# A change to a kernel

A Trainium2 kernel in raw Bass. Each change is traced through the code before it is run; then its result is given, and at the end why.

## The inputs

From the reference program:

~~~python
kernel_name = 'mk_conv_attn_hybrid_d2_conv_nhwc128_65abf6'
~~~

The reference program's inputs, by name, type and shape:

~~~text
x: float32 [16, 56, 56, 128]
L0_conv_w_qkv: float32 [128, 384]
L0_conv_pos_emb: float32 [13, 13]
L0_conv_w_out: float32 [128, 128]
L0_conv_b_out: float32 [128]
L1_attn_W: float32 [384, 128]
L1_attn_b: float32 [384]
L1_ffn_W: float32 [128, 128]
L1_ffn_V: float32 [128, 128]
L1_ffn_gamma: float32 [128]
L1_ffn_beta: float32 [128]
~~~

## The kernel

This version passes the check below. Parts that the changes do not touch are left out, as marked.

~~~python
from contextlib import ExitStack
import concourse.bass as bass
from concourse import mybir
F32 = mybir.dt.float32
ALU = mybir.AluOpType
ACT = mybir.ActivationFunctionType
AX = mybir.AxisListType
B, H, W, C = 16, 56, 56, 128
T = H * W
WS, DISP = 7, 3
HEADS, HD = 4, 32
WIN = WS * WS
NWR = H // WS
NWC = W // WS
ROWTOK = WS * W
NU = B * NWR
WPAD = 64
GROUP = 4
GN_EPS, LN_EPS, BN_EPS, DEN_EPS = 1e-5, 1e-5, 1e-5, 1e-6
CH = 112
NTILE = 4
SEGP = 128
SEGS = 28
STEPS = T // SEGS
COLS = B * SEGS
HALF = COLS // 2
SQ = 32
QUADS = C // SQ
NB = COLS // SQ
SF = SQ + 1
WARM = 12
AGREE = 5e-7
def at_least(eng, sem, value):
    if not isinstance(value, int) or value > 0:
        eng.wait_ge(sem, value)
def pipeline(step, first, last, unroll, following, join, prepare):
    for n in range(first, last):
        def other():
            if n in prepare or n >= join:
                next(following)
        step(n, n % unroll, other)
    for _ in following:
        pass
def apart(eng, passed):
    eng.sem_inc(passed, 1)
# ... lines 46 to 52 stand in the diff
    def sb(name, shape, stack=top):
        return stack.enter_context(nc.sbuf_tensor("k_" + name, shape, F32))
    psum = top.enter_context(nc.psum_tensor("k_psum", [128, 8 * 512], F32))
    bank = [psum[:, i * 512:(i + 1) * 512] for i in range(8)]
    ident = sb("ident", [128, 128])
    ones = sb("ones", [128, 128])
    exponent = sb("exponent", [128, B])
    gram = sb("gram", [128, C + 1])
    flag = top.enter_context(nc.sbuf_tensor("k_flag", [1, 1], mybir.dt.int32))
    signals = {label: top.enter_context(nc.semaphore(f"sc_{label}")) for label in SCAN_SIGNALS}
    ffn = Recurrence(nc, top, t2, ident, ones, exponent, gram, bank)
    with ExitStack() as ctx:
# ... lines 65 to 71 stand in the diff
            ffn.compare(block, bank, signals["final_out"], flag, agree)
        again = nc.values_load(flag[0:1, 0:1], min_val=0, max_val=1)
        with nc.If(again > 0):
            with nc.Fori(0, SEGS - 1):
                hand_over(nc, ffn.start, ffn.final)
                clear(nc, signals)
# ... lines 78 to 84 stand in the diff
        def sb(name, shape):
            return local.enter_context(nc.sbuf_tensor("wa_" + name, shape, F32))
        def sem(name):
            return ctx.enter_context(nc.semaphore(name))
        S = 4
        XS = 16
        AHEAD = 15
        STATS = 11
        PAIRS = NWC // 2
        EDGE = WS - DISP
        LANES = WPAD + WIN
        wqkv = sb("wqkv", [128, 3 * C])
        wout = sb("wout", [128, C])
        bout = sb("bout", [CH, C])
# ... lines 99 to 105 stand in the diff
        grouped = sb("grouped", [128, 2, 3])
        variance = sb("variance", [128, 2, 2])
        rstd = sb("rstd", [128, 2, 1])
        shift = sb("shift", [128, 2, 1])
        xn = sb("xn", [128, S, NWC, WPAD])
# ... lines 111 to 131 stand in the diff
        group_in, ones_set = sem("wa_group_in"), sem("wa_ones_set")
        bias_set, exponent_set = sem("wa_bias_set"), sem("wa_exponent_set")
        x_loaded = [sem(f"wa_x_loaded{i}") for i in range(XS)]
# ... lines 135 to 144 left out
        q_out, k_out = sem("wa_q_out"), sem("wa_k_out")
        v_ready, v_half_out, v_out = sem("wa_v_ready"), sem("wa_v_half_out"), sem("wa_v_out")
        scored, biased, peaked = sem("wa_scored"), sem("wa_biased"), sem("wa_peaked")
        lowered, raised, totalled, inverted = sem("wa_lowered"), sem("wa_raised"), sem("wa_totalled"), sem("wa_inverted")
        weighted = sem("wa_weighted")
        p_turned, p_out = sem("wa_p_turned"), sem("wa_p_out")
        attended, o_out = sem("wa_attended"), sem("wa_o_out")
        projected, summed = sem("wa_projected"), sem("wa_summed")
        x_kept = sem("wa_x_kept")
        def tiles_in(k):
            return slice(0, NTILE - 1) if k % 2 == 0 else slice(NTILE - 1, WS)
        def place(wr):
            if wr == NWR - 1:
                last = H - WS + 2
                return [(0, 2, last * W, 0, CH), (2, 1, (H - 1) * W, 0, W), (2, 1, 0, W, CH), (3, 1, W, 0, CH)]
            return [(0, NTILE - 1, (wr * WS + DISP) * W, 0, CH)] if wr % 2 == 0 else [(0, NTILE, (wr * WS + DISP - 1) * W, 0, CH)]
        STORES = {wr: len(place(wr)) for wr in range(NWR)}
        def stores_before(n, k):
            wr = k % NWR
# ... lines 164 to 172 stand in the diff
            def _(sp):
                def load_channels(n, k):
                    if not inside(n, NU):
                        return
                    at_least(sp, normed, n - XS + 1)
                    sp.dma_start(xT[:, k % XS], x_cm[:, bass.ds(n, 1), :].rearrange("p o t -> p (o t)")).then_inc(x_loaded[k % XS], 16)
                def load_tokens(n, k):
# ... lines 180 to 183 left out
                    sp.dma_start(xw[:, k % S, 0:tiles.stop - tiles.start, :], x_tok[n // 2, :, tiles, :]).then_inc(t_loaded[k % S], 16)
                def store(n, k):
                    if not inside(n, NU):
                        return
                    sp.wait_ge(summed, n + 1)
                    wr, k = k % NWR, k % S
                    for t, tiles, token, p, q in place(wr):
                        dst = x1[n // NWR, token:token + tiles * (q - p), :].rearrange("(a p) c -> p a c", p=q - p)
                        sp.dma_start(dst, y[p:q, k, t:t + tiles, :]).then_inc(stored[k], 16)
                for n in range(0, NWR, 2):
                    load_channels(n, n)
                sp.dma_start(shift_mask[:, :, :].rearrange("p a b -> p (a b)"), shift_mask_d).then_inc(late_consts, 16)
                sp.dma_start(position[:, :], position_d).then_inc(late_consts, 16)
                sp.dma_start(wout[:, :], w_out).then_inc(late_consts, 16)
                sp.dma_start(bout[:, :], bass.AP(b_out.tensor, 0, [[0, CH], [1, C]])).then_inc(late_consts, 16)
                def step(n, k, other):
# ... lines 200 to 206 stand in the diff
                        sp.wait_ge(stored[k], stores_before(NWR * (image + 1), k))
                pipeline(step, **run, following=linear["sync"](sp, await_image), join=JOIN - 3, prepare=(1 - AHEAD, 2 - AHEAD))
            @block.tensor
            def _(pe):
# ... lines 211 to 217 stand in the diff
                    m = (n + 2) // NWR
                    if m == 0:
                        pe.wait_ge(group_in, 16)
                        keep_warm(6)
                    pe.wait_ge(spread_out, (m + 1) * 2)
                    if inside(n, NU):
                        pe.wait_ge(q_out, n + 1)
                    nc.tensor.matmul(b_group, group[:, :], spread[:, ((k + 2) // NWR) % 2, :], start=True, stop=True).then_inc(group_ready, 1)
                    if m == 0:
                        keep_warm(10)
                def queries(n, k):
                    if inside(n, NU):
                        at_least(pe, q_out, n)
                        if k % NWR == NWR - 1 and inside(n + 1, NU):
                            pe.wait_ge(group_out, (n + 1) // NWR + 1)
                        nc.tensor.matmul(b_q[:, 0:ROWTOK], wqkv[:, 0:C], xn[:, k % S, :, 0:WIN], start=True, stop=True).then_inc(q_ready, 1)
# ... lines 234 to 240 stand in the diff
                        nc.tensor.matmul(b_k[:, 0:ROWTOK], wqkv[:, C:2 * C], xn[:, k % S, :, 0:WIN], start=True, stop=True).then_inc(k_ready, 1)
                def values(n, k):
                    if not inside(n, NU):
                        return
                    at_least(pe, v_out, n)
                    for p in range(PAIRS):
                        mm = nc.tensor.matmul(b_v[0:LANES, p * C:(p + 1) * C], xn[:, k % S, 2 * p:2 * p + 2, :].rearrange("p w c -> p (w c)")[:, 0:LANES],
                                              wqkv[:, 2 * C:3 * C], start=True, stop=True)
                    mm.then_inc(v_ready, 1)
                def scores(n, k):
                    if not inside(n, NU):
                        return
                    if n == 0:
                        pe.wait_ge(dve_blank, 1)
# ... lines 255 to 275 stand in the diff
                    for p in range(2):
# ... lines 277 to 283 stand in the diff
                    if not inside(n, NU):
# ... lines 285 to 297 stand in the diff
                def project(n, k):
                    if not inside(n, NU):
# ... lines 300 to 327 stand in the diff
                nc.vector.memset(b_s[:, :, :], 0.0).then_inc(dve_blank, 1)
                nc.vector.memset(ones[:, :], 1.0).then_inc(ones_set, 1)
                def set_bias(n):
# ... lines 331 to 340 stand in the diff
                    if not inside(n, NU):
                        return
                    dve.wait_ge(x_loaded[k % XS], (n // XS + 1) * 16)
                    at_least(dve, aggregated, (n - NWR) // NWR)
                    nc.vector.bn_stats(stats[:, (k // NWR) % 2, k % NWR, :], xT[:, k % XS, :]).then_inc(measured, 1)
                def aggregate(n, k):
                    if k % NWR != NWR - 3 or not inside(n + 3, NU):
                        return
                    m, i = (n + 3) // NWR, ((k + 3) // NWR) % 2
                    at_least(dve, group_ready, (n + 3 - NWR) // NWR)
                    dve.wait_ge(measured, (m + 1) * NWR)
# ... lines 352 to 355 left out
                    nc.vector.scalar_tensor_tensor(spread[:, i, 2:3], spread[:, i, 1:2], spread[:, i, 1:2], spread[:, i, 2:3],
                                                   ALU.mult, ALU.add).then_inc(spread_out, 1)
                def group_variance(n, k):
# ... lines 359 to 368 left out
                    nc.vector.tensor_scalar(variance[:, i, 1:2], variance[:, i, 0:1], 0.0, GN_EPS, ALU.max, ALU.add).then_inc(var_kept, 1)
                def add_up(n, k):
                    if inside(n, NU):
                        dve.wait_ge(raised, n + 1)
                        nc.vector.tensor_reduce(total[:, k % S, :], softmax_view(prob, k % S), AX.X, ALU.add).then_inc(totalled, 1)
# ... lines 374 to 378 left out
                def residual(n, k):
                    if not inside(n, NU):
                        return
                    dve.wait_ge(projected, n + 1)
                    dve.wait_ge(x_kept, n + 1)
# ... lines 384 to 391 stand in the diff
                    if n == 0:
                        dve.wait_ge(pool_blank, 2)
                    dve.wait_ge(v_half_out, n + 1)
                    at_least(dve, attended, (n - S + 1) * 2)
                    for par in range(2):
                        src = b_v[par * WPAD:par * WPAD + WIN, :].rearrange("p (w a b c) -> p w a b c", w=PAIRS, a=2, b=2)[:, :, :, 1 - par, :]
                        to = (1 - par) * WPAD
                        last = nc.vector.tensor_copy(vb[to:to + WIN, k % S, :, par, :, 1 - par, :], src)
                    last.then_inc(v_out, 1)
                def add_bias(n, k):
                    if not inside(n, NU):
# ... lines 403 to 411 stand in the diff
                        dve.wait_ge(biased, n + 1)
                        nc.vector.tensor_reduce(peak[:, k % S, :], softmax_view(prob, k % S), AX.X, ALU.max).then_inc(peaked, 1)
                def step(n, k, other):
# ... lines 415 to 421 stand in the diff
                    if n == -1:
                        for later in range(NWR, STATS):
# ... lines 424 to 427 left out
                    add_bias(n, k)
                    find_peak(n, k)
# ... lines 430 to 455 stand in the diff
                        at_least(act, scored, n - S + 1)
                        nc.scalar.activation(qT[:, k % S, :], b_q[:, 0:ROWTOK], ACT.Copy, scale=float(HD) ** -0.5).then_inc(q_out, 1)
                def values_out(n, k):
                    if not inside(n, NU):
                        return
                    if n == 0:
                        act.wait_ge(pool_blank, 2)
                    act.wait_ge(v_ready, n + 1)
                    at_least(act, attended, (n - S + 1) * 2)
                    for par in range(2):
                        rows_ = slice(par * WPAD, par * WPAD + WIN)
                        src = b_v[rows_, :].rearrange("p (w a b c) -> p w a b c", w=PAIRS, a=2, b=2)[:, :, :, par, :]
                        last = nc.scalar.activation(vb[rows_, k % S, :, par, :, par, :], src, ACT.Copy)
                    last.then_inc(v_half_out, 1)
                def exps(n, k):
                    if inside(n, NU):
                        act.wait_ge(lowered, n + 1)
                        nc.scalar.activation(softmax_view(prob, k % S), softmax_view(prob, k % S), ACT.Exp).then_inc(raised, 1)
                def probabilities_out(n, k, h):
                    if inside(n, NU):
                        act.wait_ge(p_turned, n * 2 + h + 1)
                        at_least(act, attended, (n - S) * 2 + h + 1)
                        nc.scalar.activation(pT[:, k % S, h].rearrange("p a b c -> p (a b c)"), b_pt[:, 0:4 * LANES], ACT.Copy).then_inc(p_out, 1)
                def attended_out(n, k):
                    if not inside(n, NU):
# ... lines 481 to 496 stand in the diff
                        other()
                    exps(n - 1, k - 1)
                    if n < JOIN:
                        other()
                pipeline(step, **run, following=linear["scalar"](act), join=JOIN, prepare=(23, 24))
            @block.gpsimd
            def _(pool):
# ... lines 504 to 510 stand in the diff
                        return
                    m, i = (n + 1) // NWR, ((k + 1) // NWR) % 2
                    pool.wait_ge(var_kept, m + 1)
                    at_least(pool, normed, n + 1 - NWR)
# ... lines 515 to 540 left out
                def keep_tokens(n, k):
                    if not inside(n, NU):
                        return
                    count = tiles_in(k).stop - tiles_in(k).start
# ... lines 545 to 565 left out
def linear_attention(nc, ctx, x1, t2, attn_wt, attn_b, masks_d, ident, ones, exponent, gram, bank,
                     ffn, signals, ffn_data):
    if True:
        def sb(name, shape):
            return ctx.enter_context(nc.sbuf_tensor("la_" + name, shape, F32))
        def sem(name):
            return ctx.enter_context(nc.semaphore(name))
        E = C + 1
        P = 128
        UNITS = B * T // (2 * P)
        CHUNKS = 2 * UNITS
        S = 4
        XS = 8
        AHEAD = 7
        ROWS = UNITS + AHEAD
        raw = sb("raw", [128, 3 * C])
        bias = sb("bias", [128, 3 * C])
        fold = sb("fold", [128, 3 * C])
# ... lines 584 to 586 left out
        masks = sb("masks", [P, 2, P])
# ... lines 588 to 598 left out
        kt = sb("kt", [P, S, 2, C])
        state = sb("state", [128, S, E])
        den = sb("den", [P, 2, 1])
# ... lines 602 to 608 stand in the diff
        stored = [sem(f"la_stored{i}") for i in range(XS)]
        measured, aggregated = sem("la_measured"), sem("la_aggregated")
# ... lines 611 to 613 left out
        v_ready, v_out = sem("la_v_ready"), sem("la_v_out")
        a_ready, a_out = sem("la_a_ready"), sem("la_a_out")
        k_turned, k_out = sem("la_k_turned"), sem("la_k_out")
        kv_ready, kept = sem("la_kv_ready"), sem("la_kept")
# ... lines 618 to 624 left out
        def table_rows(c):
            first, block = c * P, SQ * STEPS
# ... lines 627 to 643 left out
        if True:
            def sync(sp, await_image):
# ... lines 646 to 650 left out
                def load(n):
                    if not inside(n, UNITS):
                        return
                    last = (n * 2 * P + 2 * P - 1) // T
# ... lines 655 to 658 left out
                def store(n):
                    if not inside(n, UNITS):
                        return
                    sp.wait_ge(tabled, n + 1)
                    for a in range(2):
                        sp.dma_start(table_rows(2 * n + a), tn[:, n % XS, a]).then_inc(stored[n % XS], 16)
# ... lines 665 to 667 left out
                for n in steps:
# ... lines 669 to 672 left out
                    for g, (units, at, pace) in enumerate(zip(EARLY, EARLY_AT, EARLY_PACE)):
                        if n == at:
                            stored_through(units)
                        if at <= n < at + pace * len(warm_pairs) and (n - at) % pace == 0:
                            ffn.load_early(sp, ffn.tiles, signals, *warm_pairs[(n - at) // pace], slice(*EARLY_BLOCKS[g:g + 2]))
                    yield
                stored_through(UNITS)
                for j in range(len(WARM_PLAN)):
# ... lines 681 to 687 stand in the diff
                def turn_tokens(n):
                    if not inside(n, UNITS):
                        return
                    if n == 0:
                        pe.wait_ge(*released["u"])
                    pe.wait_ge(normed, n + 1)
                    at_least(pe, u_out, n)
                    for a in range(2):
                        mm = nc.tensor.transpose(b_u[:, a * P:(a + 1) * P], u[:, n % S, a, :], ident[:, :])
                    mm.then_inc(u_turned, 1)
                def queries_and_keys(n):
                    if not inside(n, UNITS):
                        return
                    if n == 0:
                        pe.wait_ge(*released["qk"])
                    at_least(pe, qk_out, n)
                    for j in range(2):
                        mm = nc.tensor.matmul(b_qk[:, j * 2 * P:(j + 1) * 2 * P], wt[:, j * C:(j + 1) * C], uT[:, n % S, :],
                                              start=True, stop=True)
                    mm.then_inc(qk_ready, 1)
                def values(n):
                    if not inside(n, UNITS):
                        return
                    if n == 0:
                        pe.wait_ge(*released["v"])
                    pe.wait_ge(u_out, n + 1)
                    at_least(pe, v_out, n)
                    for a in range(2):
                        mm = nc.tensor.matmul(b_v[:, a * C:(a + 1) * C], uT[:, n % S, a * P:(a + 1) * P],
                                              wt[:, 2 * C:3 * C], start=True, stop=True)
                    mm.then_inc(v_ready, 1)
# ... lines 719 to 724 stand in the diff
                        mm = nc.tensor.transpose(b_kt[:, a * C:(a + 1) * C], fqk[:, n % S, 1, a * P:(a + 1) * P], ident[:, :])
                    mm.then_inc(k_turned, 1)
                def scores(n):
                    if not inside(n, UNITS):
                        return
                    if n == 0:
                        pe.wait_ge(*released["at"])
                    pe.wait_ge(qk_out, n + 1)
                    at_least(pe, a_out, n)
                    for a in range(2):
                        c = slice(a * P, (a + 1) * P)
                        mm = nc.tensor.matmul(b_at[:, c], fqk[:, n % S, 1, c], fqk[:, n % S, 0, c], start=True, stop=True)
                    mm.then_inc(a_ready, 1)
                def outer(n, a):
# ... lines 739 to 747 left out
                    part = slice(64, P) if splits(c) else slice(0, P)
# ... lines 749 to 799 left out
            def scalar(act):
# ... lines 801 to 823 left out
                def keys_out(n):
                    if not inside(n, UNITS):
                        return
                    act.wait_ge(k_turned, n + 1)
                    at_least(act, kv_ready, outers(2 * (n - S) + 2))
                    nc.scalar.activation(kt[:, n % S].rearrange("p a b -> p (a b)"), b_kt[:, 0:2 * C], ACT.Copy).then_inc(k_out, 1)
# ... lines 830 to 836 left out
                def scale_tokens(n):
# ... lines 838 to 843 left out
                    for a in range(1 if n == UNITS - 1 else 2):
                        last = nc.scalar.activation(quads(u2[:, n % S, a, 0:C]), tn[:, n % XS, a, :, 0:SQ], ACT.Copy, scale=rstd[:, row, 2 + a:3 + a])
# ... lines 846 to 856 left out
            def gpsimd(pool):
# ... lines 858 to 860 left out
                def statistics(n):
# ... lines 862 to 866 left out
                    nc.gpsimd.tensor_scalar(spread[:, used], mv[:, n % S].rearrange("p l a m -> p (l a) m")[:, used, 1], LN_EPS, None,
                                            ALU.add).then_inc(spread_out, 1)
# ... lines 869 to 873 left out
                def remember(n):
                    if inside(n, UNITS):
                        pool.wait_ge(rooted, n + AHEAD + 1)
                        nc.gpsimd.tensor_copy(tn[:, n % XS, :, :, SQ], rstd[:, (n + AHEAD) % S, 2:4].unsqueeze(2).broadcast_to([P, 2, QUADS])).then_inc(tabled, 1)
                for n in steps:
                    statistics(n + 3)
                    remember(n + 3 - AHEAD)
                    if n == EARLY_AT[-1] + 6:
                        for j in range(2):
                            ffn.scale_early(pool, ffn.tiles, signals, j)
# ... lines 884 to 890 stand in the diff
                nc.vector.memset(plus_one[:, :], 1.0)
                nc.vector.memset(ve[:, :, :, C:E], 1.0)
# ... lines 893 to 901 left out
                dve.wait_ge(summed_out, 1)
                link(nc.vector.tensor_tensor(fold[:, :], bias[:, :], fold[:, :], ALU.subtract))
                nc.vector.scalar_tensor_tensor(wt[:, :], fold[:, :], 1.0 / C, raw[:, :], ALU.mult, ALU.add).then_inc(folded, 1)
                yield
                def normalise(n):
# ... lines 907 to 910 left out
                    for a in range(2):
                        if n < S:
                            last = nc.vector.scalar_tensor_tensor(u[:, n % S, a, :], xc[:, n % XS, a, :], mv[:, n % S, 0, a, 0:1],
                                                                  rstd[:, n % S, a:a + 1].broadcast_to([P, C]), ALU.subtract, ALU.mult)
                        else:
                            last = nc.vector.tensor_scalar(u[:, n % S, a, :], xc[:, n % XS, a, :], mv[:, n % S, 0, a, 0:1],
# ... lines 917 to 970 left out
                def attend(n):
                    if inside(n, UNITS):
                        dve.wait_ge(den_inv, n + 1)
                        at_least(dve, stored[n % XS], stores_through(n % XS, n))
                        at_least(dve, scaled, n - XS + 1)
                        held = quotient_bank(n)
                        for a in range(2):
                            last = nc.vector.scalar_tensor_tensor(tn[:, n % XS, a, :, 0:SQ], quads(held[:, a * E:a * E + C]), rden[:, a, :],
                                                                  quads(xc[:, n % XS, a, :]), ALU.mult, ALU.add)
                        last.then_inc(attended, 1)
# ... lines 981 to 1000 left out
        return dict(sync=sync, tensor=tensor, vector=vector, scalar=scalar, gpsimd=gpsimd, summed_out=summed_out)
class Recurrence:
    def __init__(self, nc, ctx, t2, ident, ones, exponent, gram, bank):
        def sem(name):
            return ctx.enter_context(nc.semaphore("sc_" + name))
        self.nc, self.t2 = nc, t2
        self.ident, self.ones, self.exponent, self.gram, self.bank = ident, ones, exponent, gram, bank
# ... lines 1008 to 1011 left out
    def allocate(self, ctx):
        nc = self.nc
        def sb(name, shape):
            return ctx.enter_context(nc.sbuf_tensor("sc_" + name, shape, F32))
# ... lines 1016 to 1030 left out
    def load_weights(self, sp, ffn_w, ffn_wt, ffn_vt, gamma, beta):
        sp.dma_start(self.w[:, :], ffn_w).then_inc(self.consts, 16)
        sp.dma_start(self.wT[:, :], ffn_wt).then_inc(self.consts, 16)
        sp.dma_start(self.vT[:, :], ffn_vt).then_inc(self.consts, 16)
        sp.dma_start(self.gb[:, 0:1], gamma.rearrange("(p a) -> p a", a=1)).then_inc(self.consts, 16)
# ... lines 1036 to 1042 stand in the diff
        s = WARM_PLAN[j][0] + i
        sp.dma_start(tiles["tb"][:, j, i:i + 2, blocks, :], self.t2[:, s:s + 2, blocks, :]).then_inc(signals[f"loaded{j}"], 16)
    def load_late(self, sp, tiles, signals, j):
        s, size, _ = WARM_PLAN[j]
        blocks = slice(EARLY_BLOCKS[-1], NB)
        sp.dma_start(tiles["tb"][:, j, 0:size, blocks, :], self.t2[:, s:s + size, blocks, :]).then_inc(signals[f"loaded{j}"], 16)
    def scale_tile(self, tiles, j, blocks, tile, slot):
        s, size, _ = tile
        count = blocks.stop - blocks.start
        return self.nc.gpsimd.tensor_tensor(tiles["ub"][:, slot, 0:size, blocks, :], tiles["tb"][:, j % 4, 0:size, blocks, 0:SQ],
# ... lines 1053 to 1071 left out
    def normalise_weights(self, block):
        nc, cols, bank, gram = self.nc, self.cols, self.bank, self.gram
        E = C + 1
        lowered, spread, var, root, scale = (cols[:, i:i + 1] for i in range(5))
        counts = {}
        @block.vector
        def _(dve):
# ... lines 1079 to 1141 left out
WARM_PLAN = [(STEPS - WARM, 2, False), (STEPS - WARM + 2, 4, False), (STEPS - WARM + 6, 6, False)]
# ... lines 1143 to 1158 left out
def scan(nc, block, t2, out, plan, ffn, signals, ident, bank):
# ... lines 1160 to 1165 left out
    u_made, u_turned, w_done, y_turned, summed, pool_summed, handed, final_out = (
        signals[label] for label in ("u_made", "u_turned", "w_done", "y_turned", "summed", "pool_summed", "handed", "final_out"))
    b_state = [[bank[2 * h + i] for i in range(2)] for h in range(2)]
    b_y = bank[4:6]
# ... lines 1170 to 1193 left out
        def store(j):
            s, size, _ = plan[j]
            sp.wait_ge(summed, vector_sums(j + 1))
            at_least(sp, pool_summed, pool_sums(j + 1))
            sp.dma_start(out[:, s:s + size, :, :].rearrange("p s b r -> p s (b r)"), ob[:, slot(j), 0:size, :]).then_inc(stored[slot(j)], 16)
# ... lines 1199 to 1222 left out
        def residual(j):
            if not inside(j, TILES) or not by_pool(j):
                return
            pool.wait_ge(y_turned, steps_to[j] + by_pool(j) - WARMED)
            size = by_pool(j)
            kept = ob[:, slot(j), 0:size, :].rearrange("p s (b r) -> p s b r", b=NB)
            nc.gpsimd.tensor_tensor(kept, kept, tb[:, j % 4, 0:size, :, 0:SQ], ALU.add).then_inc(pool_summed, 1)
# ... lines 1230 to 1256 left out
    def _(dve):
# ... lines 1258 to 1283 left out
        def residual(t):
            if not inside(t, NT) or t < WARMED:
                return
            j, i = where[t]
            if i < by_pool(j):
                return
            dve.wait_ge(y_turned, t - WARMED + 1)
            nc.vector.tensor_tensor(ob[:, slot(j), i, :].rearrange("p (b r) -> p b r", b=NB),
                                    b_y[t % 2][:, 0:COLS].rearrange("p (b r) -> p b r", r=SQ),
                                    tb[:, j % 4, i, :, 0:SQ], ALU.add).then_inc(summed, 1)
# ... lines 1294 to 1304 left out
    def _(act):
        act.wait_ge(ffn.ready, 2)
        for t in range(NT):
            for h in range(2):
                act.wait_ge(v_done[h], t + 1)
                at_least(act, y_turned, t - Y_STEPS - WARMED + 1)
                if t + 1 == WARMED:
                    begins = start[:, half(h)].rearrange("p (b c) -> p b c", c=SEGS)
                    ends = b_state[h][t % 2][:, 0:HALF].rearrange("p (b c) -> p b c", c=SEGS)
                    nc.scalar.activation(begins[:, :, 1:SEGS], ends[:, :, 0:SEGS - 1], ACT.Sigmoid, bias=ffn.shift_bn).then_inc(y_made[h], 1)
                else:
# ... lines 1316 to 1322 stand in the diff
    lane = np.arange(128)
    r, c = np.arange(WIN) // WS, np.arange(WIN) % WS
    far = f(-1e30)
    upper = np.where((r[:, None] >= WS - DISP) != (r[None] >= WS - DISP), far, f(0))
    left = np.where((c[:, None] >= WS - DISP) != (c[None] >= WS - DISP), far, f(0))
    shift_mask = np.zeros((128, 2, NWC, WIN), f)
    for start in (0, WPAD):
        shift_mask[start:start + WIN, 1] += upper[:, None]
        shift_mask[start:start + WIN, :, NWC - 1] += left[:, None]
    pairs = np.zeros((128, 2, NWC // 2, WIN), f)
    pairs[0:WPAD] = shift_mask[0:WPAD, :, 0::2]
    pairs[WPAD:] = shift_mask[WPAD:, :, 1::2]
# ... lines 1335 to 1343 stand in the diff
    blocks = np.roll(rolled, -DISP, 2).reshape(NU, WS, NWC, WS, C)
    x_cm = blocks.transpose(4, 0, 2, 1, 3).reshape(C, NU, ROWTOK)
    x_tok = rolled.reshape(NU // 2, WS, CH, C).transpose(0, 2, 1, 3)
    at = np.arange(WIN)
    r, c = at // WS, at % WS
    table = pos_emb[r[None] - r[:, None] + WS - 1, c[None] - c[:, None] + WS - 1]
    position = np.zeros((128, WIN), np.float32)
    position[0:WIN] = table
    position[WPAD:WPAD + WIN] = table
    return dict(x_cm=np.ascontiguousarray(x_cm), x_tok=np.ascontiguousarray(x_tok), position=position)
# ... lines 1354 to 1373 left out
~~~

## The check

Each version is built for the chip and then run in the instruction-level simulator with its race detector on. The run must end, and the outputs must be finite and agree with the reference within bounds. A version can fail by a data race, a semaphore race, a deadlock, NaN or inf, wrong values, a read of memory that it has not written, or a refusal by the build. The simulator fills memory that was never written with NaN and refuses most reads of bytes that still belong to an earlier tile.

## Change 1, to the kernel above

~~~diff
--- before.py
+++ after.py
@@ -46,7 +46,7 @@
 def inside(n, count):
     return not isinstance(n, int) or 0 <= n < count
 def build(nc, x_cm, x_tok, w_qkv, bias_d, w_out, b_out, attn_wt, attn_b, ffn_w, ffn_wt, ffn_vt, gamma, beta,
-          ident_d, shift_mask_d, masks_d, group_d, own_d, out, agree=AGREE):
+          ident_d, shift_mask_d, masks_d, group_d, out, agree=AGREE):
     x1 = nc.dram_tensor("x1", (B, T, C), F32, kind="Internal").ap()
     t2 = nc.dram_tensor("t2", (C, STEPS, NB, SF), F32, kind="Internal").ap()
     top = ExitStack()
@@ -65,7 +65,7 @@
         linear = linear_attention(nc, ctx, x1, t2, attn_wt, attn_b, masks_d, ident, ones, exponent, gram, bank,
                                   ffn, signals, (ffn_w, ffn_wt, ffn_vt, gamma, beta))
         with nc.Block() as block:
-            window_attention(nc, x_cm, x_tok, x1, w_qkv, w_out, b_out, shift_mask_d, bias_d, ident_d, group_d, own_d,
+            window_attention(nc, x_cm, x_tok, x1, w_qkv, w_out, b_out, shift_mask_d, bias_d, ident_d, group_d,
                              ident, ones, exponent, psum, bank, ctx, block, linear, ffn)
             ffn.normalise_weights(block)
             scan(nc, block, t2, out, FULL_PLAN, ffn, signals, ident, bank)
@@ -78,7 +78,7 @@
                 with nc.Block() as block:
                     scan(nc, block, t2, out, MAIN_PLAN, ffn, signals, ident, bank)
     top.close()
-def window_attention(nc, x_cm, x_tok, x1, w_qkv, w_out, b_out, shift_mask_d, position_d, ident_d, group_d, own_d,
+def window_attention(nc, x_cm, x_tok, x1, w_qkv, w_out, b_out, shift_mask_d, position_d, ident_d, group_d,
                      ident, ones, exponent, psum, bank, ctx, block, linear, ffn):
     local = ExitStack()
     if True:
@@ -99,7 +99,7 @@
         group = sb("group", [128, 128])
         position = sb("position", [128, WIN])
         shift_mask = sb("shift_mask", [128, 2 * PAIRS, WIN])
-        bias = sb("bias", [128, 2, PAIRS, 2, WIN])
+        bias = sb("bias", [128, 2, PAIRS, WIN])
         xT = sb("xT", [128, XS, ROWTOK])
         stats = sb("stats", [128, 2, NWR, 6])
         spread = sb("spread", [128, 2, 3])
@@ -111,21 +111,24 @@
         xw = sb("xw", [CH, S, NTILE, C])
         xb = sb("xb", [CH, S, NTILE, C])
         qT = sb("qT", [128, S, ROWTOK])
-        kb = sb("kb", [128, S, 2, ROWTOK])
-        own = sb("own", [128, 2])
+        kT = sb("kT", [128, S, ROWTOK])
         spare = sb("spare", [1, 1])
-        prob = sb("prob", [128, S, 2, PAIRS, 2, WPAD])
+        prob = sb("prob", [128, S, PAIRS, HEADS, WPAD])
         peak = sb("peak", [128, S, PAIRS * HEADS])
         total = sb("total", [128, S, PAIRS * HEADS])
         inv = sb("inv", [128, S, PAIRS * HEADS])
         vb = sb("vb", [128, S, PAIRS, 2, 2, 2, HD])
         pT = sb("pT", [128, S, 2, 2, 2, LANES])
-        oT = sb("oT", [128, S // 2, 2 * WS, W])
+        oT = sb("oT", [128, S // 2, 2 * WS, W + DISP])
         y = sb("y", [CH, S, NTILE, C])
         local.close()
         ffn.allocate(ctx)
-        b_q, b_k, b_v, _, _, b_pt, b_ot, b_y = bank
-        b_s = psum[:, 3 * 512:5 * 512].rearrange("p (a b) -> p a b", a=2)
+        b_q, b_k, b_v, _, _, _, _, b_pt = bank
+        b_heads = psum[:, 3 * 512:7 * 512].rearrange("p (a b) -> p a b", a=HEADS)
+        SCORED = PAIRS * WIN
+        b_s = b_heads[:, :, 0:SCORED]
+        b_ot = b_heads[:, 0:2, SCORED:SCORED + ROWTOK // 2]
+        b_y = b_heads[:, 2:4, SCORED:SCORED + 2 * C]
         b_group = b_q[:, ROWTOK + 8:ROWTOK + 11]
         first_consts, late_consts, dve_blank, pool_blank = (sem("wa_first_consts"), sem("wa_late_consts"), sem("wa_dve_blank"),
                                                             sem("wa_pool_blank"))
@@ -164,9 +167,9 @@
             per_image = sum(STORES[i] for i in range(wr % S, NWR, S))
             return 16 * (n // NWR * per_image + (STORES[wr - S] if wr >= S else 0))
         def softmax_view(tile, k):
-            return tile[:, k].rearrange("p a b c d -> p (a b c) d")[:, :, 0:WIN]
-        run = dict(first=-AHEAD, last=NU + 6, unroll=XS)
-        JOIN = NU - 3
+            return tile[:, k].rearrange("p a b c -> p (a b) c")[:, :, 0:WIN]
+        run = dict(first=-AHEAD, last=NU + 7, unroll=XS)
+        JOIN = NU - 2
         FILL = 4
         if True:
             @block.sync
@@ -200,7 +203,7 @@
                     if not isinstance(n, int) or n + AHEAD >= NWR:
                         load_channels(n + AHEAD, k + AHEAD)
                     load_tokens(n + 2, k + 2)
-                    store(n - 5, k - 5)
+                    store(n - 6, k - 6)
                     other()
                 def await_image(image):
                     for k in range(S):
@@ -211,7 +214,7 @@
                 pe.wait_ge(ones_set, 1)
                 def keep_warm(count):
                     for _ in range(count):
-                        nc.tensor.matmul(b_y[:, 0:C], ones[:, :], ones[:, :], start=True, stop=True)
+                        nc.tensor.matmul(b_pt[:, 0:C], ones[:, :], ones[:, :], start=True, stop=True)
                 def group_moments(n, k):
                     if k % NWR != NWR - 2 or not inside(n + 2, NU):
                         return
@@ -234,7 +237,7 @@
                 def keys(n, k):
                     if inside(n, NU):
                         if n == 0:
-                            pe.wait_ge(first_consts, 48)
+                            pe.wait_ge(first_consts, 32)
                             pe.wait_ge(pool_blank, 1)
                         pe.wait_ge(normed, n + 1)
                         at_least(pe, k_out, n)
@@ -255,21 +258,25 @@
                     pe.wait_ge(q_out, n + 1)
                     pe.wait_ge(k_out, n + 1)
                     at_least(pe, biased, n)
+                    at_least(pe, o_out, n - 3)
+                    at_least(pe, summed, n - 4)
                     apart(pe, pe_passed)
                     for w in range(NWC):
-                        c = w * WIN
+                        tokens = slice(w * WIN, (w + 1) * WIN)
                         part = slice(WPAD * (w % 2), WPAD * (w % 2) + WIN)
-                        for hp in range(2):
-                            heads = slice(2 * HD * hp, 2 * HD * hp + 2 * HD)
-                            mm = nc.tensor.matmul(b_s[part, hp, w // 2 * 2 * WIN:(w // 2 + 1) * 2 * WIN],
-                                                  qT[heads, k % S, c:c + WIN], kb[heads, k % S, :, c:c + WIN], start=True, stop=True)
+                        for head in range(HEADS):
+                            rows_ = slice(HD * head, HD * (head + 1))
+                            mm = nc.tensor.matmul(b_s[part, head, w // 2 * WIN:(w // 2 + 1) * WIN],
+                                                  qT[rows_, k % S, tokens], kT[rows_, k % S, tokens], start=True, stop=True,
+                                                  tile_position=(HD * head, WPAD * (w % 2)))
                     mm.then_inc(scored, 1)
                 def turn_probabilities(n, k, h):
                     if not inside(n, NU):
                         return
                     if n == 0:
-                        pe.wait_ge(first_consts, 48)
+                        pe.wait_ge(first_consts, 32)
                         pe.wait_ge(pool_blank, 3)
+                        pe.wait_ge(linear["summed_out"], 1)
                     if h == 0:
                         pe.wait_ge(weighted, n + 1)
                     at_least(pe, p_out, n * 2 + h)
@@ -277,7 +284,7 @@
                         for hp in range(2):
                             q = p * 2 + hp
                             mm = nc.tensor.transpose(b_pt[:, q * LANES:(q + 1) * LANES],
-                                                     prob[0:LANES, k % S, hp, 2 * h + p].rearrange("p j c -> p (j c)"),
+                                                     prob[0:LANES, k % S, 2 * h + p, 2 * hp:2 * hp + 2].rearrange("p j c -> p (j c)"),
                                                      ident[0:LANES, 0:LANES])
                     mm.then_inc(p_turned, 1)
                 def attend(n, k, h):
@@ -285,13 +292,13 @@
                         return
                     if h == 0:
                         pe.wait_ge(v_out, n + 1)
+                        pe.wait_ge(biased, min(n + 4, NU))
                         at_least(pe, o_out, n)
                     pe.wait_ge(p_out, n * 2 + h + 1)
                     for w in range(4):
                         for hp in range(2):
-                            c = (h * 4 + w) * WIN
                             i = WPAD * (w % 2)
-                            mm = nc.tensor.matmul(b_ot[64 * hp:64 * hp + 64, c:c + WIN],
+                            mm = nc.tensor.matmul(b_ot[64 * hp:64 * hp + 64, h, w * WIN:(w + 1) * WIN],
                                                   vb[:, k % S, h * 2 + w // 2, w % 2, hp].rearrange("p a b -> p (a b)"),
                                                   pT[:, k % S, h, w // 2, hp, i:i + WIN], start=True, stop=True)
                     mm.then_inc(attended, 1)
@@ -300,28 +307,28 @@
                         return
                     if n == 0:
                         pe.wait_ge(late_consts, 64)
-                        pe.wait_ge(linear["summed_out"], 1)
                     pe.wait_ge(o_out, n + 1)
+                    pe.wait_ge(biased, min(n + 5, NU))
                     at_least(pe, summed, n)
                     tiles = tiles_in(k)
                     for i, t in enumerate(range(tiles.start, tiles.stop)):
-                        ot = oT[:, k // 2 % 2, 2 * t:2 * t + 2, :].rearrange("p a b -> p (a b)")
-                        mm = nc.tensor.matmul(b_y[0:CH, i * C:(i + 1) * C], ot, wout[:, :], start=True, stop=True)
+                        ot = oT[:, k // 2 % 2, 2 * t:2 * t + 2, 0:W]
+                        mm = nc.tensor.matmul(b_y[0:CH, i // 2, i % 2 * C:(i % 2 + 1) * C], ot, wout[:, :], start=True, stop=True)
                     mm.then_inc(projected, 1)
                 def step(n, k, other):
                     queries(n, k)
+                    attend(n - 4, k - 4, 0)
+                    attend(n - 4, k - 4, 1)
                     turn_probabilities(n - 3, k - 3, 0)
-                    project(n - 4, k - 4)
+                    project(n - 5, k - 5)
                     values(n, k)
                     group_moments(n, k)
                     turn_probabilities(n - 3, k - 3, 1)
                     scores(n, k)
-                    attend(n - 3, k - 3, 0)
-                    attend(n - 3, k - 3, 1)
                     keys(n + 1, k + 1)
                     other()
-                released = dict(u=(q_out, NU), qk=(k_out, NU), v=(v_out, NU), at=(biased, NU), kv=(p_out, 2 * NU),
-                                num=(o_out, NU), gram=(summed, NU))
+                released = dict(u=(q_out, NU), qk=(k_out, NU), v=(v_out, NU), at=(p_out, 2 * NU), kt=(o_out, NU), kv=(o_out, NU),
+                                num=(summed, NU), gram=(summed, NU))
                 pipeline(step, **run, following=linear["tensor"](pe, released), join=JOIN, prepare=(2, 24))
             @block.vector
             def _(dve):
@@ -331,10 +338,8 @@
                     if n != 0:
                         return
                     dve.wait_ge(late_consts, 64)
-                    for slot in range(2):
-                        last = nc.vector.tensor_tensor(bias[:, :, :, slot, :].rearrange("p a b c -> p (a b) c"), shift_mask[:, :, :],
-                                                       position[:, :].unsqueeze(1).broadcast_to([128, 2 * PAIRS, WIN]), ALU.add)
-                    last.then_inc(bias_set, 1)
+                    nc.vector.tensor_tensor(bias[:, :, :, :].rearrange("p a b c -> p (a b) c"), shift_mask[:, :, :],
+                                            position[:, :].unsqueeze(1).broadcast_to([128, 2 * PAIRS, WIN]), ALU.add).then_inc(bias_set, 1)
                     dve.wait_ge(bias_set, 1)
                     dve.wait_ge(dve_blank, 1)
                 def measure(n, k):
@@ -384,8 +389,13 @@
                     at_least(dve, stored[k % S], stores_before(n, k))
                     count = tiles_in(k).stop - tiles_in(k).start
                     k %= S
-                    nc.vector.tensor_tensor(y[:, k, 0:count].rearrange("p a b -> p (a b)"), b_y[0:CH, 0:count * C],
-                                            xb[:, k, 0:count].rearrange("p a b -> p (a b)"), ALU.add).then_inc(summed, 1)
+                    if count == NTILE:
+                        kept = y[:, k].rearrange("p (a b) c -> p a (b c)", a=2)
+                        nc.vector.tensor_tensor(kept, b_y[0:CH], xb[:, k].rearrange("p (a b) c -> p a (b c)", a=2), ALU.add).then_inc(summed, 1)
+                    else:
+                        nc.vector.tensor_tensor(y[:, k, 0:2].rearrange("p a b -> p (a b)"), b_y[0:CH, 0],
+                                                xb[:, k, 0:2].rearrange("p a b -> p (a b)"), ALU.add)
+                        nc.vector.tensor_tensor(y[:, k, 2], b_y[0:CH, 1, 0:C], xb[:, k, 2], ALU.add).then_inc(summed, 1)
                 def values_out(n, k):
                     if not inside(n, NU):
                         return
@@ -403,9 +413,9 @@
                         return
                     dve.wait_ge(scored, n + 1)
                     at_least(dve, p_turned, (n - S + 1) * 2)
-                    nc.vector.tensor_tensor(prob[:, k % S].rearrange("p a b c d -> p a (b c) d")[:, :, :, 0:WIN],
-                                            b_s[:, :, 0:ROWTOK].rearrange("p a (b c) -> p a b c", c=WIN),
-                                            bias[:, int(k % NWR == NWR - 1)].rearrange("p a b c -> p (a b) c").unsqueeze(1).broadcast_to([128, 2, 2 * PAIRS, WIN]),
+                    nc.vector.tensor_tensor(prob[:, k % S].rearrange("p a b c -> p b a c")[:, :, :, 0:WIN],
+                                            b_s.rearrange("p a (b c) -> p a b c", c=WIN),
+                                            bias[:, int(k % NWR == NWR - 1)].unsqueeze(1).broadcast_to([128, HEADS, PAIRS, WIN]),
                                             ALU.add).then_inc(biased, 1)
                 def find_peak(n, k):
                     if inside(n, NU):
@@ -415,7 +425,7 @@
                     aggregate(n, k)
                     add_up(n - 2, k - 2)
                     invert(n - 2, k - 2)
-                    residual(n - 4, k - 4)
+                    residual(n - 5, k - 5)
                     if not NWR <= n + STATS < STATS:
                         measure(n + STATS, k + STATS)
                     group_variance(n, k)
@@ -430,26 +440,23 @@
                     if n >= FILL:
                         values_out(n, k)
                     other()
-                pipeline(step, **run, following=linear["vector"](dve), join=JOIN, prepare=(3, 20))
+                pipeline(step, **run, following=linear["vector"](dve), join=JOIN, prepare=(2, 20))
             @block.scalar
             def _(act):
                 for n in range(1, NWR, 2):
                     nc.scalar.dma_start(xT[:, n], x_cm[:, n, :]).then_inc(x_loaded[n], 16)
                 nc.scalar.dma_start(group[:, :], group_d).then_inc(group_in, 16)
                 nc.scalar.dma_start(wqkv[:, :], w_qkv).then_inc(first_consts, 16)
-                nc.scalar.dma_start(own[:, :], own_d).then_inc(first_consts, 16)
                 nc.scalar.dma_start(ident[:, :], ident_d).then_inc(first_consts, 16)
                 act.wait_ge(exponent_set, 1)
                 nc.scalar.activation(spare[:, :], exponent[0:1, 0:1], ACT.Exp)
-                act.wait_ge(first_consts, 48)
+                act.wait_ge(first_consts, 32)
                 def keys_out(n, k):
                     if not inside(n, NU):
                         return
                     act.wait_ge(k_ready, n + 1)
                     at_least(act, scored, n - S + 1)
-                    for slot in range(2):
-                        last = nc.scalar.activation(kb[:, k % S, slot, :], b_k[:, 0:ROWTOK], ACT.Identity, scale=own[:, slot:slot + 1])
-                    last.then_inc(k_out, 1)
+                    nc.scalar.activation(kT[:, k % S, :], b_k[:, 0:ROWTOK], ACT.Copy).then_inc(k_out, 1)
                 def queries_out(n, k):
                     if inside(n, NU):
                         act.wait_ge(q_ready, n + 1)
@@ -481,16 +488,17 @@
                         return
                     act.wait_ge(attended, n * 2 + 2)
                     at_least(act, projected, n - S + 1 + (k + 1) % 2)
-                    src = b_ot[:, 0:ROWTOK].rearrange("p (w r c) -> p w r c", w=NWC, r=WS)
                     dst = oT[:, k // 2 % 2, k % 2 * WS:k % 2 * WS + WS]
-                    nc.scalar.activation(dst[:, :, DISP:W - EDGE].rearrange("p r (w c) -> p w r c", c=WS), src[:, 0:NWC - 1], ACT.Copy)
-                    nc.scalar.activation(dst[:, :, W - EDGE:W], src[:, NWC - 1, :, 0:EDGE], ACT.Copy)
-                    nc.scalar.activation(dst[:, :, 0:DISP], src[:, NWC - 1, :, EDGE:WS], ACT.Copy).then_inc(o_out, 1)
+                    for h in range(2):
+                        src = b_ot[:, h].rearrange("p (w r c) -> p w r c", w=NWC // 2, r=WS)
+                        first = DISP + h * W // 2
+                        nc.scalar.activation(dst[:, :, first:first + W // 2].rearrange("p r (w c) -> p w r c", c=WS), src, ACT.Copy)
+                    nc.scalar.activation(dst[:, :, 0:DISP], src[:, NWC // 2 - 1, :, EDGE:WS], ACT.Copy).then_inc(o_out, 1)
                 def step(n, k, other):
+                    keys_out(n, k)
+                    queries_out(n, k)
                     attended_out(n - 4, k - 4)
-                    keys_out(n, k)
                     probabilities_out(n - 3, k - 3, 0)
-                    queries_out(n, k)
                     values_out(n, k)
                     probabilities_out(n - 3, k - 3, 1)
                     if n >= JOIN:
@@ -504,7 +512,7 @@
                 nc.gpsimd.memset(exponent[:, :], -0.5).then_inc(exponent_set, 1)
                 nc.gpsimd.memset(xn[:, :, :, WIN:WPAD], 0.0).then_inc(pool_blank, 1)
                 nc.gpsimd.memset(vb[:, :, :, :, :, :, :], 0.0).then_inc(pool_blank, 1)
-                nc.gpsimd.memset(prob[:, :, :, :, :, WIN:WPAD].rearrange("p k h a b c -> p (k h a b) c"), 0.0).then_inc(pool_blank, 1)
+                nc.gpsimd.memset(prob[:, :, :, :, WIN:WPAD].rearrange("p k a b c -> p (k a b) c"), 0.0).then_inc(pool_blank, 1)
                 pool.wait_ge(exponent_set, 1)
                 def root(n, k):
                     if k % NWR != NWR - 1 or not inside(n + 1, NU):
@@ -602,7 +610,7 @@
         rden = sb("rden", [P, 2, 1])
         tn = sb("tn", [P, XS, 2, QUADS, SF])
         u2 = sb("u2", [P, S, 2, E])
-        b_u, b_qk, b_v, b_at, b_kt, b_kv, b_num, b_gram = bank
+        b_u, b_qk, b_v, b_kt, b_kv, b_num, b_gram, b_at = bank
         consts, prep, summed, summed_out = sem("la_consts"), sem("la_prep"), sem("la_summed"), sem("la_summed_out")
         folded = sem("la_folded")
         loaded = [sem(f"la_loaded{i}") for i in range(XS)]
@@ -681,7 +689,7 @@
                     ffn.load_late(sp, ffn.tiles, signals, j)
             def tensor(pe, released):
                 pe.wait_ge(consts, 48)
-                nc.tensor.matmul(b_gram[:, 0:3 * C], ones[:, :], raw[:, :], start=True, stop=True).then_inc(summed, 1)
+                nc.tensor.matmul(b_at[:, 0:3 * C], ones[:, :], raw[:, :], start=True, stop=True).then_inc(summed, 1)
                 yield
                 pe.wait_ge(folded, 1)
                 yield
@@ -719,6 +727,8 @@
                 def turn_keys(n):
                     if not inside(n, UNITS):
                         return
+                    if n == 0:
+                        pe.wait_ge(*released["kt"])
                     pe.wait_ge(qk_out, n + 1)
                     at_least(pe, k_out, n)
                     for a in range(2):
@@ -884,7 +894,7 @@
                     yield
             def vector(dve):
                 dve.wait_ge(summed, 1)
-                nc.vector.tensor_copy(fold[:, :], b_gram[:, 0:3 * C]).then_inc(summed_out, 1)
+                nc.vector.tensor_copy(fold[:, :], b_at[:, 0:3 * C]).then_inc(summed_out, 1)
                 yield
                 nc.vector.memset(mv[:, :, :, :, :], 1.0)
                 nc.vector.memset(minus_one[:, :], -1.0)
@@ -1036,7 +1046,7 @@
         sp.dma_start(self.gb[:, 1:2], beta.rearrange("(p a) -> p a", a=1)).then_inc(self.consts, 16)
     def keep_warm(self, count):
         for _ in range(count):
-            self.nc.tensor.matmul(self.bank[6][:, 0:C], self.ones[:, :], self.ones[:, :], start=True, stop=True)
+            self.nc.tensor.matmul(self.bank[5][:, 0:C], self.ones[:, :], self.ones[:, :], start=True, stop=True)
     def try_sigmoid(self, act):
         self.nc.scalar.activation(self.flag_f[:, :], self.ones[0:1, 0:1], ACT.Sigmoid)
     def load_early(self, sp, tiles, signals, j, i, blocks):
@@ -1316,7 +1326,7 @@
                     nc.scalar.activation(ffn.state(t)[:, half(h)], b_state[h][t % 2][:, 0:HALF], ACT.Sigmoid, bias=ffn.shift_bn).then_inc(y_made[h], 1)
 _DATA = ["x_cm", "x_tok", "L0_conv_w_qkv", "position", "L0_conv_w_out", "L0_conv_b_out", "attn_wt", "L1_attn_b",
          "L1_ffn_W", "ffn_wt", "ffn_vt", "L1_ffn_gamma", "L1_ffn_beta"]
-_CONSTS = ["ident", "shift_mask", "masks", "group", "own"]
+_CONSTS = ["ident", "shift_mask", "masks", "group"]
 def constants():
     import numpy as np
     f = np.float32
@@ -1335,9 +1345,8 @@
     causal = lane[:, None] <= lane[None]
     masks = np.stack([causal, causal & (lane[:, None] // 64 == lane[None] // 64)], 1).astype(f)
     group = (lane[:, None] // GROUP == lane[None] // GROUP).astype(f) / f(GROUP)
-    own = (lane[:, None] // HD % 2 == np.arange(2)[None]).astype(f)
     return dict(ident=np.eye(128, dtype=f),
-                shift_mask=np.ascontiguousarray(pairs.reshape(128, -1)), masks=masks.reshape(128, -1), group=group, own=own)
+                shift_mask=np.ascontiguousarray(pairs.reshape(128, -1)), masks=masks.reshape(128, -1), group=group)
 def local_layouts(x, pos_emb):
     import numpy as np
     rolled = np.roll(x, -DISP, 1)
~~~

### Trace

1. Hunks in order.
- `own_d`/`own` go from arguments, SBUF, constants, DMA.
- `bias` loses its slot dim; `kb` becomes `kT`; `prob` becomes `[128,S,PAIRS,HEADS,WPAD]`; `oT` rows widen to W+3.
- Banks: `b_pt` is bank 7. Banks 3-6 hold `b_s` (cols 0:196), `b_ot` in 3,4 (196:392), `b_y` in 5,6 (196:452).
- Ends move: last NU+7, JOIN NU-2, `store(n - 6)`, `project(n - 5)`, `attend(n - 4)`, `residual(n - 5)`.
- Waits: first_consts 32; new biased/o_out/summed waits; summed_out moves to `turn_probabilities`; `released` is remapped.
- DVE prepare becomes (2, 20); scores use K=32 with `tile_position`.
- ACT order and `attended_out` are rewritten.
- Linear banks are permuted, with a new `kt` wait; ffn `keep_warm` moves to bank 5.

2. Constants. Two DMAs increment `first_consts` (wqkv, ident), so 32 is the full count. The printed waiters, two in PE and one in ACT, all say 32. No printed line still names `own` or `kb`.

3. Shapes of the scores. SCORED = 4*49 = 196, ROWTOK//2 = 196 and 2*C = 256, so b_ot ends at 392 and b_y at 452, within 512. Head h reads qT/kT partitions 32h to 32h+31 and writes bank 3+h at partitions 0:49 or 64:113. Can two row tiles meet in one bank, the collision the Trainium skill's PSUM page names? Each bank receives scores from one row tile only, because the bank index is the head; even and odd windows differ only by column tile. attend and project use the full 128 rows, so they overlap every row group and do not run beside a score matmul.

4. Rows never written by scores, 49:64 and 113:128, are read by `add_bias`. `memset(b_s[:, :, :], 0.0)` covers all four banks over cols 0:196, and scores at n=0 waits dve_blank. Later matmuls in the same bank use other columns; first_mm clears bits and keeps data. No accumulation group of scores, attend or project spans two matmuls, so cleared bits harm nothing.

5. Do PE writes in banks 3-6 meet another engine's read?
- scores(n) waits biased n (add_bias n-1 done), o_out n-3 (attended_out n-4 done), summed n-4 (residual n-5 done).
- attend(n-4) waits biased min(n, NU) and o_out n-4.
- project(n-5) waits biased min(n, NU), o_out n-4, summed n-5.

At n=10: scores(10) starts only after the DVE read of scores(9), the ACT read of b_ot for unit 6, and the DVE read of b_y for unit 5. All readers of those banks are covered. ACT against DVE: attended_out(6) follows attend(6), which needed biased 10; add_bias(10) needs scores(10), which needed o_out 7. So the two reads never overlap. At the tail min(.., NU) keeps the same meaning, since add_bias(NU-1) gives NU.

6. Does a cycle arise from these waits? PE step n: queries(n), attend(n-4), turn(n-3,0), project(n-5), values, group_moments(n), turn(n-3,1), scores(n), keys(n+1), other(). attend(10-4) needs biased 10 from DVE step 9, and p_out for unit 6 from ACT step 9. ACT step 10 first does keys_out(10), whose k_ready came from PE step 9, then queries_out(10) from the first PE item, then attended_out(6), whose attend precedes. probabilities_out(7,0) follows and releases turn(7,1). DVE step 10 does residual(5), needing project(5), which precedes scores(10) on PE; add_bias(10) comes after it. ACT values_out(10) needs attended 14, that is attend(6), already issued. The printed chain has no cycle.

7. Pool's `keep_tokens` is cut after its `count` line. Residual runs one step later, so a wait there on `summed` would have one step less room. The deciding lines are left out.

8. summed_out. PE does the 384-column matmul into bank 7 at the end of step 2 (prepare 2). DVE copies it at the end of step 2 (prepare 2). PE step 3 turn_probabilities(0,0) waits summed_out before writing bank 7. Could DVE be stuck before it? Its step 2 needs scores(2), issued in PE step 2. With prepare at 3, DVE would have needed scores(3), behind that wait; the move to 2 removes that. keep_warm into b_pt runs at step -2, with no reader yet.

9. oT. attended_out: h=0 writes columns 3:31, h=1 writes 31:59, from views w=4, r=7, c=7. The last window lands at 52:59; columns 56:59 are spill, and 0:3 get its c=4..6 from the h=1 `src`. So 0:W is complete. The reuse wait for an even unit m is projected m-2, covering units m-4 and m-3, the pair formerly in that slot.

10. project's stationary operand is `[128, 2, 56]`, not flat. M = 112, row step 59. A multi-dim moving operand, `xn[:, k % S, :, 0:WIN]`, is already taken against a flat output; for the stationary side the Trainium skill describes an operand as a start plus step/count pairs after dim 0, so the pattern is encodable. A builder shape check remains a small doubt.

11. Residual. Odd units: `kept` is `[112,2,256]` against `b_y[0:CH]`, the same. Even units: tiles 0,1 in bank 5, tile 2 in bank 6; two instructions, the increment on the second. VectorE is strict FIFO, and vb's copies in `values_out` are signalled in that form too. The b_y columns read are the ones project wrote.

12. Softmax layout. `add_bias` views prob as p, head, pair, key, with the input p, head, pair, key and bias broadcast over heads: three free dims. `softmax_view` gives 16 groups, matching `peak`. turn_probabilities takes heads 2hp, 2hp+1 for pair 2h+p: 128 contiguous columns, whose transposed rows j*64+key match vb's layout. Pad columns are zeroed by Pool, and pool_blank 3 is waited.

13. Slots. vb: values_out(n) waits attend(n-4), S=4. pT: attended (n-S)*2+h+1. prob: p_turned (n-3)*2. All hold with attend one step later.

14. Linear hand-over. Bank 3 kt and 4 kv: o_out NU, which implies biased NU. 5 num and 6 gram: summed NU. 7 at: p_out 2*NU. 0, 1, 2 as before. Could the `kt` wait block PE before attend(NU-1) at step NU+3? JOIN = NU-2 gives linear trips 0..4 by then. The order inside the linear loop is left out; JOIN moved by one with attend, so a trip keeps its distance from attend, though `num` now waits one more step and the new `kt` wait has no former margin to compare. Sharing names inside `linear_attention` keeps later code consistent; ffn keep_warm still hits b_num's bank.

15. SBUF shrinks: bias, kb and own drop far more than oT's 2*14*3*4 = 336 bytes gained. The last window step is NU+6, while store(NU-1) needs NU+5, so it is reached.

16. Weighing. No printed line fails. The riskiest new access is scores writing banks 3-6 beside ACT's b_ot and DVE's b_y reads, closed by `at_least(pe, o_out, n - 3)` and `at_least(pe, summed, n - 4)`. Remaining doubts are a hang through Pool's unseen waits or the linear trip order, and a builder objection to the stationary pattern. The forecast is a pass.

Verdict before the run: it passes the check (chance of passing: 77 in 100).

### Result

The version was refused by the build.

~~~text
AssertionError: matmul: the stationary operand (lhsT) lowers to [[1652, 128], [59, 2], [1, 56]], which must be a [K, M] pattern with exactly one free dimension (got 3 dims including the partition dim); slice or rearrange lhsT so its free dims merge (the compiler back end: "RHS AP can only have one free dimension")
  line 332, in _: pipeline(step, **run, following=linear["tensor"](pe, released), join=JOIN, prepare=(2, 24))
  line 41, in pipeline: step(n, n % unroll, other)
  line 323, in step: project(n - 5, k - 5)
  line 316, in project: mm = nc.tensor.matmul(b_y[0:CH, i // 2, i % 2 * C:(i % 2 + 1) * C], ot, wout[:, :], start=True, stop=True)
~~~

## Trying a fix

The build refuses `ot` as `lhsT` in `project`. In [[1652, 128], [59, 2], [1, 56]], 1652 is 2*14*59, the `oT` row per partition; 59 is `W + DISP`; 2 rows of 56 tokens are taken by `0:W`. This stationary operand needs one free dimension, and rows of 56 at step 59 cannot merge. Step 10 saw this shape but judged it encodable. The widened `oT` and the unflattened `ot` set it off. The repair must give 112 contiguous columns, so `oT` returns to width `W`. `attended_out` must then stop window 7 at column 56: its half copies 4 and 3 whole windows, and `EDGE` columns go to 52:56. The other printed stationary slices have one free dimension or merge.

~~~diff
--- before.py
+++ after.py
@@ -120,5 +120,5 @@
         vb = sb("vb", [128, S, PAIRS, 2, 2, 2, HD])
         pT = sb("pT", [128, S, 2, 2, 2, LANES])
-        oT = sb("oT", [128, S // 2, 2 * WS, W + DISP])
+        oT = sb("oT", [128, S // 2, 2 * WS, W])
         y = sb("y", [CH, S, NTILE, C])
         local.close()
@@ -313,5 +313,5 @@
                     tiles = tiles_in(k)
                     for i, t in enumerate(range(tiles.start, tiles.stop)):
-                        ot = oT[:, k // 2 % 2, 2 * t:2 * t + 2, 0:W]
+                        ot = oT[:, k // 2 % 2, 2 * t:2 * t + 2, :].rearrange("p a b -> p (a b)")
                         mm = nc.tensor.matmul(b_y[0:CH, i // 2, i % 2 * C:(i % 2 + 1) * C], ot, wout[:, :], start=True, stop=True)
                     mm.then_inc(projected, 1)
@@ -492,6 +492,7 @@
                     for h in range(2):
                         src = b_ot[:, h].rearrange("p (w r c) -> p w r c", w=NWC // 2, r=WS)
-                        first = DISP + h * W // 2
-                        nc.scalar.activation(dst[:, :, first:first + W // 2].rearrange("p r (w c) -> p w r c", c=WS), src, ACT.Copy)
+                        first, whole = DISP + h * W // 2, NWC // 2 - h
+                        nc.scalar.activation(dst[:, :, first:first + whole * WS].rearrange("p r (w c) -> p w r c", c=WS), src[:, 0:whole], ACT.Copy)
+                    nc.scalar.activation(dst[:, :, W - EDGE:W], src[:, NWC // 2 - 1, :, 0:EDGE], ACT.Copy)
                     nc.scalar.activation(dst[:, :, 0:DISP], src[:, NWC // 2 - 1, :, EDGE:WS], ACT.Copy).then_inc(o_out, 1)
                 def step(n, k, other):
~~~

Two rows of 56 now merge into one free dimension of 112. The copies fill 3:31, 31:52, 52:56 and 0:3, so each column is written once, and `o_out` still rises once, on the last copy. `oT` shrinks by 336 bytes per partition. The refusal came at step 5 of the tensor block, so the vector and scalar blocks and any hang or race in left-out Pool and linear lines are still untested. A pass is likely. Chance of passing: 77 in 100.

The patched version passed the check.

The pass bears out the cause: with one free dimension the build accepts `project`, and the run then clears the vector, scalar, Pool and linear code that the forecast left open; the patched version was not run on a chip. The patch cures the fault for the check and adds no wait. It gives up the widened row and the three-copy `attended_out`, which now takes four copies. No other printed stationary operand needs mending. The try's "must give 112 contiguous columns" asks more than the assertion, which wants one free dimension; contiguous columns are one way to get it.

## Why change 1 failed

The deciding rule comes from the builder's assertion: without `perf_mode=DoubleRow`, a stationary operand must be a `[K, M]` pattern with exactly one free dimension. What the operand encoding could hold does not matter there, nor does what a moving operand may be. Before the change, `project` took whole rows of `oT`, each exactly `W` long, and flattened them with `.rearrange("p a b -> p (a b)")`, so two token rows followed each other without a gap.

On a chip. The build refuses this version, so no program exists and nothing reaches a chip.

The trace in hindsight. Step 10 had the right place and the right numbers, "`[128, 2, 56]`, not flat. M = 112, row step 59", then closed it with "so the pattern is encodable". It assumed that what the operand encoding can hold is also what a stationary operand may be, and it leaned on `xn[:, k % S, :, 0:WIN]`, which is a moving operand. The printed contrast is in `values`, which flattens its stationary slice of `xn` before cutting `[:, 0:LANES]`, while the moving operand `xn[:, k % S, :, 0:WIN]` of `queries` and `keys` stays multi-dimensional. Step 16 kept the doubt but ranked it too low, and its "No printed line fails" is false: the printed matmul that takes `ot` in `project` is the line that the build refused.

Step 4 says the memset covers columns 0:196 and calls every later write in those banks "other columns"; the score matmuls rewrite the same columns, though on other partitions, so its conclusion about rows 49:64 and 113:128 stands, and the patched version passed with it. Step 9 is right about the spill but did not connect its 59-wide row to the matmul that reads it. The doubts about Pool's unseen waits and the linear trip order did not come true in the run of the patched version.

To carry over. When a change pads a tile's row or drops a flattening `rearrange`, write out the steps of each matmul's stationary operand: unless the matmul uses `perf_mode=DoubleRow`, its free dimensions must merge into one, even where a moving operand may keep several.
